# Causal latent attention plus shared and top-2 routed experts, 8192 tokens

A Trainium2 kernel in Tile, and a series of changes to it. Each change is traced through the code, then its result is given.

The first phase normalises tokens in groups of 512, projects queries, keys and values into `qT`, `kT` and `vv`, runs the shared expert into `acc_d`, and ranks each token's two experts to give slots in 143 blocks of 128. Attention then works on pairs of 128-query blocks: DVE scales and masks scores into E tiles, queued Activation exponentials run through `exps`, PE transposes the rows, and `products` accumulates into `oT` and copies the result over the used queries in `qT`. Pairs 0 to 6 run while the routing table is filled; then 72 expert steps gather tokens and write `y_d`, with the scores of pair 7 issued among the last of them; then pairs 7 to 15 run with `combine` calls that add attention, shared and routed parts into `out`. PE, DVE and Activation keep program order under `manual_schedule` from the scores of pair 0 on, and Tile supplies the semaphores and slot waits.

## The inputs

The reference program's inputs, by name, type and shape:

~~~text
L0_attn_x: float32 [2, 4096, 512]
L0_attn_W_to_kv: float32 [128, 512]
L0_attn_W_compress: float32 [64, 128]
L0_attn_ln_gamma: float32 [64]
L0_attn_ln_beta: float32 [64]
L0_attn_W_q_comp: float32 [64, 64]
L0_attn_W_kv_comp: float32 [128, 64]
L0_attn_W_comp2lat: float32 [128, 64]
L0_attn_W_out_res: float32 [512, 128]
L0_attn_b_out_res: float32 [512]
L0_ffn_router_w: float32 [16, 512]
L0_ffn_gate_w: float32 [16, 512, 256]
L0_ffn_up_w: float32 [16, 512, 256]
L0_ffn_down_w: float32 [16, 256, 512]
L0_ffn_shared_gate_w: float32 [512, 512]
L0_ffn_shared_up_w: float32 [512, 512]
L0_ffn_shared_down_w: float32 [512, 512]
~~~

## The kernel

This version passes the check below.

~~~python
from contextlib import ExitStack
import concourse.bass as bass
import concourse.tile as tile
from concourse import mybir
from concourse.masks import make_identity
from concourse._compat import with_exitstack
F32 = mybir.dt.float32
I32 = mybir.dt.int32
U32 = mybir.dt.uint32
AF = mybir.ActivationFunctionType
ALU = mybir.AluOpType
AX = mybir.AxisListType
DRAM = bass.MemoryType.DRAM
PSUM = bass.MemoryType.PSUM
SP = mybir.EngineType.SP
ORDERED = {mybir.EngineType.PE, mybir.EngineType.DVE, mybir.EngineType.Activation}
P = 128
NB, T, D = 2, 4096, 512
NTOK = NB * T
NT = NTOK // P
NG = NTOK // 512
GPB = T // 512
NPR = T // 256
NPA = 7
DC = 64
NE, FE, FS = 16, 256, 512
TOPK = 2
EPS = 1e-5
NEG = -1e30
SCALE = 1.0 / 8.0
SB = 256
NPF = -(-(NTOK * TOPK - NE * (SB - 1)) // SB)
NBLK = (NTOK * TOPK + NE * (P - 1)) // P
NSG = NBLK - 2 * NPF
NU = NPF + NSG
NSLOT = NBLK * P
WBUFS = 3
GBUFS = 6
@with_exitstack
def tile_mla_then_moe(
    ctx: ExitStack,
    tc: tile.TileContext,
    x: bass.AP,
    W_to_kv: bass.AP,
    W_compress: bass.AP,
    ln_gamma: bass.AP,
    ln_beta: bass.AP,
    W_q_comp: bass.AP,
    W_kv_comp: bass.AP,
    W_comp2lat: bass.AP,
    W_out_res: bass.AP,
    b_out_res: bass.AP,
    router_w: bass.AP,
    gate_w: bass.AP,
    up_w: bass.AP,
    down_w: bass.AP,
    shared_gate_w: bass.AP,
    shared_up_w: bass.AP,
    shared_down_w: bass.AP,
    rope: bass.AP,
    out: bass.AP,
):
    nc = tc.nc
    mm, tr = nc.tensor.matmul, nc.tensor.transpose
    V, S, G = nc.vector, nc.scalar, nc.gpsimd
    dram = ctx.enter_context(tc.tile_pool(name="dram", bufs=1, space=DRAM))
    xn_d = dram.tile([NTOK, D + TOPK], F32, name="xn_d")
    acc_d = dram.tile([NTOK, D], F32, name="acc_d")
    y_d = dram.tile([NSLOT, D], F32, name="y_d")
    ps = ctx.enter_context(tc.tile_pool(name="ps", bufs=2, space=PSUM))
    def psA(name):
        return ps.tile([P, 2, 512], F32, tag="A", name=name)
    def psB(name):
        return ps.tile([P, 512], F32, tag="B", name=name)
    def psO(name, second=False):
        return ps.tile([P, 512], F32, tag="T" if second else "O", name=name, bufs=1)
    keep = ctx.enter_context(tc.tile_pool(name="keep", bufs=1))
    def kept(shape, dtype, name):
        return keep.tile(shape, dtype, tag=name, name=name)
    ident = kept([P, P], F32, "ident")
    make_identity(nc, ident)
    eps_t = kept([P, 1], F32, "eps_t")
    G.memset(eps_t, EPS)
    mask = kept([P, 512], F32, "mask")
    G.memset(mask, 0.0)
    G.affine_select(out=mask[:, 384:512], in_=mask[:, 384:512], compare_op=ALU.is_ge, fill=NEG,
                    base=0, pattern=[[-1, P]], channel_multiplier=1)
    qT = [kept([P, 512], F32, f"qT{h}") for h in range(GPB)]
    kT = [kept([P, 512], F32, f"kT{h}") for h in range(GPB)]
    vv = [kept([P, NB, 4, DC], F32, f"vv{h}") for h in range(GPB)]
    WO = kept([P, D], F32, "WO")
    rl = kept([P, NB, 2 * NPR], F32, "rl")
    pos_all = kept([P, TOPK, NT], U32, "pos_all")
    pos = [pos_all[:, k] for k in range(TOPK)]
    table = kept([P, NBLK], U32, "table")
    choice = kept([P, NBLK], F32, "choice")
    eb = kept([1, NU], I32, "eb")
    iot = kept([P, NBLK], F32, "iot")
    G.iota(iot, pattern=[[1, NBLK]], base=0, channel_multiplier=0, allow_small_or_imprecise_dtypes=True)
    at = ctx.enter_context(tc.tile_pool(name="at", bufs=2))
    tb = ctx.enter_context(tc.tile_pool(name="rt", bufs=1))
    ones = tb.tile([P, P], F32, name="ones")
    G.memset(ones, 1.0)
    tri = tb.tile([P, P], F32, name="tri")
    G.memset(tri, 1.0)
    G.affine_select(out=tri, in_=tri, compare_op=ALU.is_gt, fill=0.0, base=0,
                    pattern=[[1, P]], channel_multiplier=-1)
    oh = [tb.tile([P, NT, NE], F32, name=f"oh{k}") for k in range(TOPK)]
    ranks = tb.tile([P, TOPK, NT], F32, name="ranks")
    rank = [ranks[:, k] for k in range(TOPK)]
    run = tb.tile([P, NE], F32, name="run0")
    G.memset(run, 0.0)
    tok = tb.tile([P, TOPK, NT], F32, name="tok")
    pid = tb.tile([P, 1], F32, name="pid")
    G.iota(pid, pattern=[[1, 1]], base=0, channel_multiplier=1, allow_small_or_imprecise_dtypes=True)
    G.iota(tok, pattern=[[1, TOPK], [TOPK * P, NT]], base=0, channel_multiplier=TOPK, allow_small_or_imprecise_dtypes=True)
    ft2 = tb.tile([P, 1], F32, name="ft2")
    code = tb.tile([P, NE], F32, name="code")
    sums = [tb.tile([P, 2, NE], F32, name=f"sums{u}") for u in range(2)]
    codes = tb.tile([P, TOPK, NT], F32, name="codes")
    lo = tb.tile([P, TOPK, NT], F32, name="lo")
    hi = tb.tile([P, TOPK, NT], F32, name="hi")
    def offsets():
        cnt_i = tb.tile([P, NE], I32, name="cnt_i")
        V.tensor_copy(cnt_i, run)
        V.tensor_scalar(cnt_i, cnt_i, SB.bit_length() - 1, None, ALU.logical_shift_right)
        fr = tb.tile([P, 2, NE], F32, name="fr")
        V.tensor_copy(fr[:, 0, :], cnt_i)
        rem = tb.tile([P, NE], F32, name="rem")
        V.scalar_tensor_tensor(rem, fr[:, 0, :], -float(SB), run, ALU.mult, ALU.add)
        V.tensor_scalar(cnt_i, rem, float(P - 1), None, ALU.add)
        V.tensor_scalar(cnt_i, cnt_i, P.bit_length() - 1, None, ALU.logical_shift_right)
        V.tensor_copy(fr[:, 1, :], cnt_i)
        ca, cb = sums
        V.tensor_copy(ca, fr)
        s = 1
        while s < NE:
            V.tensor_copy(cb[:, :, 0:s], ca[:, :, 0:s])
            V.tensor_tensor(cb[:, :, s:], ca[:, :, s:], ca[:, :, 0:NE - s], ALU.add)
            ca, cb = cb, ca
            s *= 2
        V.tensor_scalar(ft2, ca[:, 0, NE - 1:NE], 2.0, None, ALU.mult)
        exc = tb.tile([P, 2, NE], F32, name="exc")
        V.tensor_tensor(exc, ca, fr, ALU.subtract)
        V.scalar_tensor_tensor(code, fr[:, 0, :], 128.0, exc[:, 0, :], ALU.mult, ALU.add)
        off = tb.tile([P, NE], F32, name="off")
        V.scalar_tensor_tensor(off, fr[:, 0, :], -2.0, exc[:, 1, :], ALU.mult, ALU.add)
        V.tensor_scalar(off, off, ft2, None, ALU.add)
        V.scalar_tensor_tensor(code, code, 256.0, off, ALU.mult, ALU.add)
        sums[:] = [ca, cb]
    def offsets_of_tokens():
        for k in range(TOPK):
            (V if k == 0 else G).tensor_tensor(oh[k], oh[k], code.unsqueeze(1).to_broadcast([P, NT, NE]), ALU.mult)
        for k in range(TOPK):
            V.tensor_reduce(codes[:, k, :], oh[k], AX.X, ALU.add)
    def slots():
        ci = tb.tile([P, TOPK, NT], U32, name="ci")
        V.tensor_copy(ci, codes)
        part = tb.tile([P, TOPK, NT], U32, name="part")
        field = []
        for shift, bits in ((15, 7), (8, 7), (0, 8)):
            V.tensor_scalar(part, ci, shift, (1 << bits) - 1, ALU.logical_shift_right, ALU.bitwise_and)
            f_k = tb.tile([P, TOPK, NT], F32, name=f"field{shift}")
            V.tensor_copy(f_k, part)
            field.append(f_k)
        fF, fA, fB = field
        V.scalar_tensor_tensor(fF, fF, float(SB), ranks, ALU.mult, ALU.is_le)
        V.scalar_tensor_tensor(fB, fA, -2.0, fB, ALU.mult, ALU.add)
        V.tensor_tensor(fB, fB, fF, ALU.mult)
        V.scalar_tensor_tensor(fA, fA, float(SB), ranks, ALU.mult, ALU.add)
        V.scalar_tensor_tensor(fA, fB, float(P), fA, ALU.mult, ALU.add)
        V.tensor_copy(pos_all, fA)
        V.tensor_scalar(part, pos_all, P - 1, None, ALU.bitwise_and)
        V.tensor_copy(lo, part)
        V.tensor_scalar(part, pos_all, 7, None, ALU.logical_shift_right)
        V.tensor_copy(hi, part)
    def experts_of_units():
        fb = tb.tile([P, 1], F32, name="fb")
        V.tensor_scalar(fb, pid, float(NPF), None, ALU.add)
        V.scalar_tensor_tensor(fb, pid, 2.0, fb, ALU.mult, ALU.min)
        ends = tb.tile([P, 2 * NE], F32, name="ends")
        V.tensor_scalar(ends[:, 0:NE], sums[0][:, 0, :], 2.0, None, ALU.mult)
        V.tensor_scalar(ends[:, NE:], sums[0][:, 1, :], ft2, None, ALU.add)
        V.tensor_scalar(ends, ends, fb, None, ALU.is_le)
        eu = tb.tile([P, 1], F32, name="eu")
        V.tensor_reduce(eu, ends, AX.X, ALU.add)
        over = tb.tile([P, 1], F32, name="over")
        V.tensor_tensor(over, fb, ft2, ALU.is_ge)
        V.scalar_tensor_tensor(eu, over, -float(NE), eu, ALU.mult, ALU.add)
        V.tensor_scalar(eu, eu, float(NE - 1), None, ALU.min)
        return eu
    def experts_to_row(eu):
        pt = psB("pt_eu")
        tr(pt[0:1, 0:P], eu, ident)
        V.tensor_copy(eb, pt[0:1, 0:NU])
    with tc.tile_pool(name="p1w", bufs=1) as pw:
        gam = pw.tile([P, 1], F32, name="gam")
        bet = pw.tile([P, 1], F32, name="bet")
        RC = pw.tile([P, 4, NE + DC], F32, name="RC")
        Wqk = pw.tile([P, P], F32, name="Wqk")
        Wqk_r = pw.tile([P, P], F32, name="Wqk_r")
        WvT = pw.tile([P, DC], F32, name="WvT")
        b_bc = pw.tile([P, D], F32, name="b_bc")
        Wg = pw.tile([P, 4, FS], F32, name="Wg")
        Wu = pw.tile([P, 4, FS], F32, name="Wu")
        Wd = pw.tile([P, 4, D], F32, name="Wd")
        with tc.tile_pool(name="pro", bufs=1) as pro:
            rw = pro.tile([NE, D], F32, name="rw")
            S.dma_start(out=rw, in_=router_w)
            wtk = pro.tile([P, D], F32, name="wtk")
            S.dma_start(out=wtk, in_=W_to_kv)
            wcm = pro.tile([DC, P], F32, name="wcm")
            S.dma_start(out=wcm, in_=W_compress)
            wqk = pro.tile([P, 2, DC], F32, name="wqk")
            wv = pro.tile([DC, 2, DC], F32, name="wv")
            wcl = pro.tile([P, 2, DC], F32, name="wcl")
            for u in range(2):
                S.dma_start(out=wqk[0:DC, u, :], in_=W_q_comp)
                S.dma_start(out=wqk[DC:P, u, :], in_=W_kv_comp[0:DC, :])
                S.dma_start(out=wv[:, u, :], in_=W_kv_comp[DC:P, :])
                S.dma_start(out=wcl[:, u, :], in_=W_comp2lat)
                S.dma_start(out=gam[u * DC:(u + 1) * DC, :], in_=ln_gamma.unsqueeze(1))
                S.dma_start(out=bet[u * DC:(u + 1) * DC, :], in_=ln_beta.unsqueeze(1))
            wor = pro.tile([P, 4, P], F32, name="wor")
            S.dma_start(out=wor, in_=W_out_res.rearrange("(c p) l -> p c l", p=P))
            G.dma_start(out=Wg, in_=shared_gate_w.rearrange("(c p) f -> p c f", p=P))
            G.dma_start(out=Wu, in_=shared_up_w.rearrange("(c p) f -> p c f", p=P))
            G.dma_start(out=Wd, in_=shared_down_w.rearrange("(c p) f -> p c f", p=P))
            S.dma_start(out=b_bc, in_=b_out_res.partition_broadcast(P))
            pt = psB("pt_rw")
            for c in range(4):
                tr(pt[:, c * NE:(c + 1) * NE], rw[:, c * P:(c + 1) * P], ident[:NE, :NE])
            V.tensor_copy(RC[:, :, 0:NE], pt[:, 0:4 * NE].rearrange("p (c e) -> p c e", e=NE))
            pt = psB("pt_wcm")
            tr(pt[:, 0:DC], wcm, ident[:DC, :DC])
            wcmT = pro.tile([P, DC], F32, name="wcmT")
            V.tensor_copy(wcmT, pt[:, 0:DC])
            pt = psB("pt_wc")
            for c in range(4):
                mm(out=pt[:, c * DC:(c + 1) * DC], lhsT=wtk[:, c * P:(c + 1) * P], rhs=wcmT,
                   start=True, stop=True)
            V.tensor_copy(RC[:, :, NE:], pt[:, 0:4 * DC].rearrange("p (c e) -> p c e", e=DC))
            pt = psB("pt_qk")
            tr(pt[:, 0:P], wqk.rearrange("p u d -> p (u d)"), ident)
            tr(pt[:, P:P + DC], wv.rearrange("p u d -> p (u d)"), ident[:DC, :DC])
            V.tensor_copy(Wqk, pt[:, 0:P])
            V.tensor_copy(WvT, pt[:, P:P + DC])
            for h in (0, DC):
                V.tensor_scalar(Wqk_r[:, h:h + 32], Wqk[:, h + 32:h + 64], -1.0, None, ALU.mult)
                V.tensor_copy(Wqk_r[:, h + 32:h + 64], Wqk[:, h:h + 32])
            pt = psB("pt_wor")
            for c in range(4):
                tr(pt[:, c * P:(c + 1) * P], wor[:, c, :], ident)
            wsum = pro.tile([P, D], F32, name="wsum")
            V.tensor_tensor(wsum, pt, wtk, ALU.add)
            pt = psB("pt_wo")
            mm(out=pt, lhsT=wcl.rearrange("p u d -> p (u d)"), rhs=wsum, start=True, stop=True)
            V.tensor_copy(WO, pt)
        with tc.tile_pool(name="p1", bufs=2) as p1:
            def load_x(g):
                t = p1.tile([P, 4, D], F32, tag="x", name=f"x{g}")
                nc.sync.dma_start(
                    out=t, in_=x[g * 512:(g + 1) * 512, :].rearrange("(i p) d -> p i d", p=P)
                )
                return t
            def rstd_of(mv, n, name):
                r = p1.tile([P, n], F32, tag="rstd", name=name, bufs=4)
                S.activation(r, mv[:, :, 1], AF.Sqrt, bias=eps_t)
                V.reciprocal(r, r)
                return r
            def front(g, xt):
                st = p1.tile([P, 4, 6], F32, tag="st", name=f"st{g}")
                mv = p1.tile([P, 4, 2], F32, tag="mv", name=f"mv{g}")
                for i in range(4):
                    V.bn_stats(st[:, i, :], xt[:, i, :])
                    V.bn_aggr(mv[:, i, :], st[:, i, :])
                r = rstd_of(mv, 4, f"rx{g}")
                xn = p1.tile([P, 4, D + TOPK], F32, tag="xn", name=f"xn{g}")
                for i in range(4):
                    V.tensor_scalar(xn[:, i, 0:D], xt[:, i, :], mv[:, i, 0:1], r[:, i:i + 1],
                                    ALU.subtract, ALU.mult)
                G.tensor_tensor(xt, xt, b_bc.unsqueeze(1).to_broadcast([P, 4, D]), ALU.add)
                return (xn,)
            def rank_of(g, idx8):
                nonlocal run
                j = slice(g * 4, g * 4 + 4)
                idf = p1.tile([P, 4, TOPK], F32, tag="idf", name=f"idf{g}")
                V.tensor_copy(idf, idx8[:, :, 0:TOPK])
                for k in range(TOPK):
                    V.tensor_tensor(oh[k][:, j, :], iot[:, 0:NE].unsqueeze(1).to_broadcast([P, 4, NE]),
                                    idf[:, :, k:k + 1].to_broadcast([P, 4, NE]), ALU.is_equal)
                both = p1.tile([P, 4, NE], F32, tag="both", name=f"both{g}")
                G.tensor_tensor(both, oh[0][:, j, :], oh[1][:, j, :], ALU.add)
                pt = psB(f"prk{g}")
                for u, W in enumerate((tri, ones)):
                    mm(out=pt[:, u * 64:(u + 1) * 64], lhsT=W, rhs=both.rearrange("p i e -> p (i e)"),
                       start=True, stop=True)
                sl = p1.tile([P, 4, NE], F32, tag="sl", name=f"sl{g}")
                for i in range(4):
                    V.tensor_tensor(sl[:, i, :], pt[:, i * NE:(i + 1) * NE], run, ALU.add)
                    nxt = tb.tile([P, NE], F32, tag="run", name=f"run{g}_{i}", bufs=3)
                    V.tensor_tensor(nxt, pt[:, 64 + i * NE:64 + (i + 1) * NE], run, ALU.add)
                    run = nxt
                for k in range(TOPK):
                    t = p1.tile([P, 4, NE], F32, tag="rkt", name=f"rkt{g}_{k}")
                    G.tensor_tensor(t, oh[k][:, j, :], sl, ALU.mult)
                    V.tensor_reduce(rank[k][:, j], t, AX.X, ALU.add)
            def group(g, xt, xn, cn, ahead):
                xnT = p1.tile([P, 4, 512], F32, tag="xnT", name=f"xnT{g}", bufs=1)
                for c in range(4):
                    pt = psB(f"pt{g}_{c}")
                    for i in range(4):
                        tr(pt[:, i * P:(i + 1) * P], xn[:, i, c * P:(c + 1) * P], ident)
                    (S.copy if c % 2 else V.tensor_copy)(xnT[:, c, :], pt)
                plc = psO(f"plc{g}")
                lc = plc.rearrange("p (i f) -> p i f", f=P)
                for i in range(4):
                    for c in range(4):
                        mm(out=lc[:, i, 0:NE + DC], lhsT=xnT[:, c, i * P:(i + 1) * P], rhs=RC[:, c, :],
                           start=(c == 0), stop=(c == 3))
                lg = p1.tile([P, 4, NE], F32, tag="lg", name=f"lg{g}")
                V.tensor_copy(lg, lc[:, :, 0:NE])
                st = p1.tile([P, 4, 6], F32, tag="st", name=f"stc{g}")
                mv = p1.tile([P, 4, 2], F32, tag="mv", name=f"mvc{g}")
                for i in range(4):
                    V.bn_stats(st[:, i, :], lc[:, i, NE:NE + DC])
                    V.bn_aggr(mv[:, i, :], st[:, i, :])
                r = rstd_of(mv, 4, f"rc{g}")
                b = g // GPB
                for i in range(4):
                    V.tensor_scalar(cn[:, i, b, :], lc[:, i, NE:NE + DC], mv[:, i, 0:1], r[:, i:i + 1],
                                    ALU.subtract, ALU.mult)
                top8 = p1.tile([P, 4, 8], F32, tag="top8", name=f"top8{g}")
                idx8 = p1.tile([P, 4, 8], U32, tag="idx8", name=f"idx8{g}")
                for i in range(4):
                    V.max(out=top8[:, i, :], in_=lg[:, i, :])
                    V.max_index(out=idx8[:, i, :], in_max=top8[:, i, :], in_values=lg[:, i, :])
                dl = p1.tile([P, 4, 1], F32, tag="dl", name=f"dl{g}")
                V.tensor_tensor(dl, top8[:, :, 1:2], top8[:, :, 0:1], ALU.subtract)
                S.activation(dl, dl, AF.Exp)
                ww = p1.tile([P, 4, 1], F32, tag="ww", name=f"ww{g}")
                V.tensor_scalar(ww, dl, 1.0, None, ALU.add)
                V.reciprocal(ww, ww)
                V.tensor_copy(xn[:, :, D:D + 1], ww)
                V.tensor_tensor(xn[:, :, D + 1:D + 2], dl, ww, ALU.mult)
                nxt = ahead()
                nc.sync.dma_start(
                    out=xn_d[g * 512:(g + 1) * 512, :].rearrange("(i p) d -> p i d", p=P), in_=xn
                )
                hT = p1.tile([P, 4, 512], F32, tag="hT", name=f"hT{g}", bufs=1)
                for f in range(4):
                    gu = psA(f"gu{g}_{f}")
                    for u, W in enumerate((Wg, Wu)):
                        for c in range(4):
                            mm(out=gu[:, u, :], lhsT=W[:, c, f * P:(f + 1) * P], rhs=xnT[:, c, :],
                               start=(c == 0), stop=(c == 3))
                    sg = p1.tile([P, 512], F32, tag="sg", name=f"sg{g}_{f}")
                    S.activation(sg, gu[:, 0, :], AF.Silu)
                    V.tensor_tensor(hT[:, f, :], sg, gu[:, 1, :], ALU.mult)
                rank_of(g, idx8)
                ac = p1.tile([P, 4, D], F32, tag="ac", name=f"ac{g}", bufs=1)
                for i in range(4):
                    pd = psO(f"pd{g}_{i}", second=(i % 2 == 0))
                    for f in range(4):
                        mm(out=pd, lhsT=hT[:, f, i * P:(i + 1) * P], rhs=Wd[:, f, :],
                           start=(f == 0), stop=(f == 3))
                    V.tensor_tensor(ac[:, i, :], pd, xt[:, i, :], ALU.add)
                nc.sync.dma_start(
                    out=acc_d[g * 512:(g + 1) * 512, :].rearrange("(i p) d -> p i d", p=P), in_=ac
                )
                if nxt is None:
                    offsets()
                    eu.append(experts_of_units())
                    offsets_of_tokens()
                    slots()
                return nxt
            eu = []
            def project(h, cn):
                cs = p1.tile([P, 2, 512], F32, tag="cs", name=f"cs{h}")
                nc.sync.dma_start(out=cs, in_=rope[:, :, h * 512:(h + 1) * 512])
                pt = psB(f"ptc{h}")
                for i in range(4):
                    tr(pt[:, i * P:(i + 1) * P], cn[:, i].rearrange("p b d -> p (b d)"), ident)
                chT = p1.tile([P, 512], F32, tag="chT", name=f"chT{h}")
                V.tensor_scalar(chT, pt, gam, bet, ALU.mult, ALU.add)
                for w, dst in ((0, qT[h]), (DC, kT[h])):
                    qk = psA(f"qk{h}_{w}")
                    for u, W in enumerate((Wqk, Wqk_r)):
                        for b in range(NB):
                            e = slice(b * DC, (b + 1) * DC)
                            mm(out=qk[e, u, :], lhsT=W[e, w:w + DC], rhs=chT[e, :], start=True, stop=True)
                    ro = p1.tile([P, 2, 512], F32, tag="ro", name=f"ro{h}_{w}")
                    V.tensor_tensor(ro, qk, cs, ALU.mult)
                    G.tensor_tensor(dst, ro[:, 0, :], ro[:, 1, :], ALU.add)
                pv = psA(f"pv{h}")
                for i in range(4):
                    for b in range(NB):
                        e = slice(b * DC, (b + 1) * DC)
                        mm(out=pv[:, b, i * DC:(i + 1) * DC], lhsT=chT[e, i * P:(i + 1) * P],
                           rhs=WvT[e, :], start=True, stop=True)
                S.copy(vv[h].rearrange("p b i d -> p b (i d)"), pv[:, :, 0:4 * DC])
            seq = [b * GPB + h for h in range(GPB) for b in range(NB)]
            x_first = load_x(seq[0])
            cur = (x_first, *front(seq[0], x_first))
            cn = None
            for n, g in enumerate(seq):
                def ahead(n=n):
                    if n + 1 == len(seq):
                        return None
                    t = load_x(seq[n + 1])
                    return (t, *front(seq[n + 1], t))
                if g < GPB:
                    cn = p1.tile([P, 4, NB, DC], F32, tag="cn", name=f"cn{g}")
                cur = group(g, *cur, cn, ahead)
                if g >= GPB:
                    project(g - GPB, cn)
            experts_to_row(eu.pop())
    waiting = []
    def exps(n, upto=None):
        while waiting and (n > 0 or (upto is not None and any(k <= upto for k, _ in waiting))):
            waiting.pop(0)[1]()
            n -= 1
    def bank_pair(name):
        t = psA(name)
        return t[:, 0, :], t[:, 1, :]
    def score_steps(E_tile, p, banks=bank_pair):
        rows = ([], [])
        steps = []
        for i in range(2):
            qb = 2 * p + i
            n = (qb + 1) * P
            nch = (n + 511) // 512
            mx = at.tile([P, NB, 8], F32, tag="mx", name=f"mx{qb}", bufs=4)
            sm = at.tile([P, NB, 4], F32, tag="sm", name=f"sm{qb}", bufs=4)
            nb = at.tile([P, NB], F32, tag="nb", name=f"nb{qb}", bufs=4)
            def chunk(c, i=i, qb=qb, n=n, nch=nch, mx=mx, sm=sm, nb=nb):
                w = min(512, n - c * 512)
                if c % 2 == 0:
                    rows[i].append(E_tile(p, f"E{qb}_{c}"))
                E = rows[i][c // 2]
                sc = banks(f"s{qb}_{c}")
                q = qT[p // 2][:, (qb % 4) * P:(qb % 4 + 1) * P]
                for b in range(NB):
                    e = slice(b * DC, (b + 1) * DC)
                    mm(out=sc[b][:, 0:w], lhsT=q[e, :], rhs=kT[c][e, 0:w], start=True, stop=True)
                o = (c % 2) * 512
                for b in range(NB):
                    dst, m = E[:, b, o:o + w], mx[:, b, c:c + 1]
                    if c == nch - 1:
                        V.tensor_tensor_reduce(out=dst, in0=sc[b][:, 0:w], in1=mask[:, 512 - w:], scale=SCALE,
                                               scalar=NEG, op0=ALU.add, op1=ALU.max, accum_out=m)
                    else:
                        V.tensor_scalar(dst, sc[b][:, 0:w], SCALE, None, ALU.mult, ALU.max, accum_out=m)
                if c < nch - 1:
                    return
                V.tensor_reduce(nb, mx[:, :, 0:nch], AX.X, ALU.max, negate=True)
                def piece(c, b, last):
                    w = min(1024, n - c * 1024)
                    E = rows[i][c][:, b, 0:w]
                    S.activation(E, E, AF.Exp, bias=nb[:, b:b + 1], accum_out=sm[:, b, c:c + 1])
                    if last:
                        r = rl[:, :, qb]
                        V.tensor_reduce(r, sm[:, :, 0:len(rows[i])], AX.X, ALU.add)
                        V.reciprocal(r, r)
                for c in range(len(rows[i])):
                    for b in range(NB):
                        last = c == len(rows[i]) - 1 and b == NB - 1
                        waiting.append(((p, c), lambda c=c, b=b, last=last: piece(c, b, last)))
            for c in range(nch):
                steps.append(lambda c=c, chunk=chunk: chunk(c))
        return rows, steps
    def attention(E_tile, first, last, rows, extras, alternate, E_read=lambda t: None):
        late = []
        def products(p, oT, eTs, n):
            for j, (eT, q0) in eTs:
                for b in range(NB):
                    mm(out=oT[b * DC:(b + 1) * DC, q0:256], lhsT=vv[j // 4][:, b, j % 4, :],
                       rhs=eT[:, b, q0:], start=(j == 0), stop=(j == n - 1))
            if eTs[-1][0] == n - 1:
                V.tensor_copy(qT[p // 2][:, (p % 2) * 256:(p % 2 + 1) * 256], oT[:, 0:256])
        for p in range(first, last):
            nxt, steps = score_steps(E_tile, p + 1) if p + 1 < last else (None, [])
            oT = psO(f"oT{p}", alternate and p % 2 == 1)
            more = extras(p)
            n, M = 2 * p + 2, p + 1
            early = max(1, M - 2)
            for m in range(M):
                exps(0, (p, (2 * m + 1) // 8))
                eTs = []
                for u in range(2):
                    j = 2 * m + u
                    i0 = 1 if j == n - 1 else 0
                    pt = psB(f"et{p}_{j}")
                    for b in range(NB):
                        for i in range(i0, 2):
                            tr(pt[:, b * 256 + i * P:b * 256 + (i + 1) * P],
                               rows[i][j // 8][:, b, (j % 8) * P:(j % 8 + 1) * P], ident)
                    if j % 8 == 7 or j == n - 1:
                        for i in range(2):
                            E_read(rows[i][j // 8])
                    eT = at.tile([P, NB, 256], F32, tag="eT", name=f"eT{p}_{j}", bufs=5)
                    (V.tensor_copy if u == 1 and alternate and m % 3 == 0 else S.copy)(
                        eT[:, :, i0 * P:], pt.rearrange("p (b q) -> p b q", b=NB)[:, :, i0 * P:])
                    eTs.append((j, (eT, i0 * P)))
                for f in more[len(more) * m // M:len(more) * (m + 1) // M]:
                    f()
                if m < early:
                    for f in steps[len(steps) * m // early:len(steps) * (m + 1) // early]:
                        f()
                exps(2)
                if late:
                    late.pop()()
                late.append(lambda p=p, oT=oT, eTs=eTs, n=n: products(p, oT, eTs, n))
            rows = nxt
        late.pop()()
    ring_k = ctx.enter_context(tc.tile_pool(name="rk", bufs=4))
    on_way = tc.tile_pool(name="wx", bufs=1)
    wx = on_way.__enter__()
    ring_a = tc.tile_pool(name="ra", bufs=4)
    ra_ = ring_a.__enter__()
    def E_of(pool, name):
        return pool.tile([P, NB, 1024], F32, tag="E", name=name)
    def E_first(p, name):
        return E_of(ring_k if p % 2 or p == 0 else ra_, name)
    assert NPA % 2 == 1
    in_order = tc.manual_schedule(engines=ORDERED)
    in_order.__enter__()
    rows, todo = score_steps(E_first, 0)
    for f in todo:
        f()
    exps(9)
    ptab = psO("ptab", second=True)
    def fill_table(n):
        j, k = n // TOPK * 4, n % TOPK
        ol = ra_.tile([P, 4, P], F32, tag="ol", name=f"ol{n}", bufs=3)
        V.tensor_tensor(ol, iot[:, 0:P].unsqueeze(1).to_broadcast([P, 4, P]),
                        lo[:, k, j:j + 4].unsqueeze(2).to_broadcast([P, 4, P]), ALU.is_equal)
        oht = ra_.tile([P, 4, NBLK], F32, tag="oht", name=f"oht{n}", bufs=3)
        V.tensor_tensor(oht, iot.unsqueeze(1).to_broadcast([P, 4, NBLK]),
                        hi[:, k, j:j + 4].unsqueeze(2).to_broadcast([P, 4, NBLK]), ALU.is_equal)
        G.tensor_tensor(oht, oht, tok[:, k, j:j + 4].unsqueeze(2).to_broadcast([P, 4, NBLK]), ALU.mult)
        tabled.append((ol, oht))
    tabled = []
    fills = NT // 4 * TOPK
    def add_table(n):
        ol, oht = tabled[n]
        for i in range(4):
            mm(out=ptab[:, 0:NBLK], lhsT=ol[:, i, :], rhs=oht[:, i, :], start=(n == 0 and i == 0),
               stop=(n == fills - 1 and i == 3))
    units = []
    for n in range(NPF):
        units.append((n, [2 * n, 2 * n + 1]))
        if n < NSG:
            units.append((NPF + n, [2 * NPF + n]))
    flow = [(u, blk) for u, blks in units for blk in blks]
    steps2 = [flow[n:n + 2] for n in range(0, len(flow), 2)]
    weights = {}
    gathered = {}
    def fetch(u):
        e = nc.values_load(
            eb[0:1, u:u + 1], engines=[SP], min_val=0, max_val=NE - 1,
            skip_runtime_bounds_check_because="a count of at most 16 flags, held to 15 on the chip",
        )
        k = len(weights) % (WBUFS + 1)
        pool, bufs = (wx, WBUFS) if k < WBUFS else (ex, 1)
        wgu = pool.tile([P, 4, 2 * FE], F32, tag="wgu", name=f"wgu{u}", bufs=bufs)
        wdn = pool.tile([P, 2, D], F32, tag="wdn", name=f"wdn{u}", bufs=bufs)
        nc.sync.dma_start(
            out=wgu[:, :, 0:FE],
            in_=gate_w[bass.ds(e, 1), :, :].rearrange("e (c p) f -> p (e c) f", p=P))
        nc.sync.dma_start(
            out=wgu[:, :, FE:],
            in_=up_w[bass.ds(e, 1), :, :].rearrange("e (c p) f -> p (e c) f", p=P))
        nc.sync.dma_start(
            out=wdn,
            in_=down_w[bass.ds(e, 1), :, :].rearrange("e (c p) f -> p (e c) f", p=P))
        weights[u] = wgu, wdn
    def fetch_for(t, upto=NU):
        todo = steps2[t] if upto == NU else units[:upto]
        for u, _ in todo:
            if u not in weights:
                fetch(u)
    def gather_for(t):
        for _, n in steps2[t] if t < len(steps2) else []:
            x_n = wx.tile([P, D + TOPK], F32, tag="xg", name=f"xg{n}", bufs=GBUFS)
            G.indirect_dma_start(
                out=x_n, out_offset=None, in_=xn_d,
                in_offset=bass.IndirectOffsetOnAxis(ap=table[:, n:n + 1], axis=0))
            gathered[n] = x_n
    def table_done():
        both = tb.tile([P, NBLK], U32, name="both")
        V.tensor_copy(both, ptab[:, 0:NBLK])
        V.tensor_scalar(table, both, 1, None, ALU.logical_shift_right)
        V.tensor_scalar(both, both, 1, None, ALU.bitwise_and)
        V.tensor_copy(choice, both)
    filling = [lambda: fill_table(0), lambda: fill_table(1), lambda: fetch_for(0, WBUFS)]
    for n in range(fills):
        if n + 2 < fills:
            filling.append(lambda n=n: fill_table(n + 2))
        filling.append(lambda n=n: add_table(n))
    filling += [table_done, lambda: [gather_for(t) for t in range(GBUFS // 2)]]
    macros = NPA * (NPA + 1) // 2 - NPA
    def fill(p):
        k = len(filling)
        done = p * (p + 1) // 2
        return filling[k * done // macros:k * (done + p + 1) // macros]
    attention(E_first, 0, NPA, rows, fill, False)
    ring_a.__exit__(None, None, None)
    with tc.tile_pool(name="ex", bufs=2) as ex:
        fetch_for(1)
        xts = {}
        acts = {}
        slot_w = {}
        def x_T(t):
            xt = ex.tile([P, 2, 4, P], F32, tag="xt", name=f"xt{t}")
            for v, (_, n) in enumerate(steps2[t]):
                x_n = gathered.pop(n)
                pt = psB(f"pxt{n}")
                for c in range(4):
                    tr(pt[:, c * P:(c + 1) * P], x_n[:, c * P:(c + 1) * P], ident)
                V.tensor_copy(xt[:, v].rearrange("p c t -> p (c t)"), pt)
                w = ex.tile([P, 1], F32, tag="sw", name=f"sw{n}", bufs=10)
                V.tensor_tensor(w, x_n[:, D + 1:D + 2], x_n[:, D:D + 1], ALU.subtract)
                V.scalar_tensor_tensor(w, w, choice[:, n:n + 1], x_n[:, D:D + 1], ALU.mult, ALU.add)
                slot_w[n] = w
            xts[t] = xt
        def gate_up(t):
            xt = xts.pop(t)
            pg = psA(f"pg{t}")
            h = ex.tile([P, 2, FE], F32, tag="h", name=f"eh{t}")
            for v, (u, n) in enumerate(steps2[t]):
                for c in range(4):
                    mm(out=pg[:, v, :], lhsT=xt[:, v, c, :], rhs=weights[u][0][:, c, :],
                       start=(c == 0), stop=(c == 3))
            for v, (_, n) in enumerate(steps2[t]):
                sg = ex.tile([P, FE], F32, tag="sg", name=f"esg{n}")
                S.activation(sg, pg[:, v, 0:FE], AF.Silu)
                V.tensor_tensor(h[:, v, :], sg, pg[:, v, FE:], ALU.mult)
            acts[t] = h
        def h_T(t):
            h = acts[t]
            w = len(steps2[t])
            pt = psO(f"pht{t}", second=(t % 2 == 1))
            for v in range(w):
                for c in range(2):
                    k = v * 2 + c
                    tr(pt[:, k * P:(k + 1) * P], h[:, v, c * P:(c + 1) * P], ident)
            hT = ex.tile([P, 4, P], F32, tag="ehT", name=f"ehT{t}")
            V.tensor_copy(hT[:, 0:2 * w].rearrange("p c t -> p (c t)"), pt[:, 0:w * FE])
            acts[t] = hT
        def down(t):
            hT = acts.pop(t)
            py = psA(f"py{t}")
            for v, (u, n) in enumerate(steps2[t]):
                for c in range(2):
                    mm(out=py[:, v, :], lhsT=hT[:, v * 2 + c, :], rhs=weights[u][1][:, c, :],
                       start=(c == 0), stop=(c == 1))
            for v, (_, n) in enumerate(steps2[t]):
                y = ex.tile([P, D], F32, tag="y", name=f"y{n}", bufs=4)
                S.activation(y, py[:, v, :], AF.Copy, scale=slot_w.pop(n))
                S.dma_start(out=y_d[n * P:(n + 1) * P, :], in_=y)
        rows, todo = score_steps(E_first, NPA, lambda name: [psB(f"{name}_{b}") for b in range(NB)])
        half = len(todo) // 2
        t0 = len(steps2) - 6 - len(todo)
        for t in range(2):
            x_T(t)
        for t in range(len(steps2) + 1):
            if t < len(steps2):
                fetch_for(min(t + 2, len(steps2) - 1))
                if t:
                    gather_for(t - 1 + GBUFS // 2)
                gate_up(t)
            if t0 <= t < t0 + len(todo):
                todo[t - t0]()
            if t:
                down(t - 1)
            if t >= t0 + half:
                exps(1)
            if t + 2 < len(steps2):
                x_T(t + 2)
            if t < len(steps2):
                h_T(t)
    on_way.__exit__(None, None, None)
    rb_ = ctx.enter_context(tc.tile_pool(name="rb", bufs=8))
    fin = ctx.enter_context(tc.tile_pool(name="fin", bufs=2))
    live = []
    def E_rest(p, name):
        pool = rb_ if sum(t[0] is rb_ for t in live) < 8 else ring_k
        t = E_of(pool, name)
        live.append((pool, t))
        return t
    def E_read(t):
        live[:] = [e for e in live if e[1] is not t]
    parts = {}
    def load_parts(p):
        if p >= NPR:
            return
        tiles = {}
        for i in range(2):
            for b in range(NB):
                j = b * (NT // NB) + 2 * p + i
                t = fin.tile([P, D], F32, tag="ac", name=f"fac{j}", bufs=12)
                nc.sync.dma_start(out=t, in_=acc_d[j * P:(j + 1) * P, :])
                tiles[i, b] = j, t
        for k in range(TOPK):
            for j, t in tiles.values():
                G.indirect_dma_start(
                    out=t, out_offset=None, in_=y_d,
                    in_offset=bass.IndirectOffsetOnAxis(ap=pos[k][:, j:j + 1], axis=0),
                    compute_op=ALU.add)
        parts[p] = tiles
    def combine(p, i):
        if i == 0:
            load_parts(p + 2)
        qb = 2 * p + i
        po = psA(f"po{qb}")
        for b in range(NB):
            e = slice(b * DC, (b + 1) * DC)
            mm(out=po[:, b, :], lhsT=qT[p // 2][e, (qb % 4) * P:(qb % 4 + 1) * P], rhs=WO[e, :],
               start=True, stop=True)
        for b in range(NB):
            j, a = parts[p][i, b]
            V.scalar_tensor_tensor(a, po[:, b, :], rl[:, b, qb:qb + 1], a, ALU.mult, ALU.add)
            nc.sync.dma_start(out=out[j * P:(j + 1) * P, :], in_=a)
    due = {}
    for c in range(NPR - 1):
        for i in range(2):
            due[6 + 7 * c + 3 * i] = (c, i)
    ends = {p: (p + 1) * (p + 2) // 2 - NPA * (NPA + 1) // 2 for p in range(NPA, NPR)}
    assert all(7 * c + 6 >= ends.get(c, 0) for c in range(NPR - 1)) and max(due) < ends[NPR - 1]
    def sums_of(p):
        first = ends[p] - (p + 1)
        return [lambda x=x: combine(*due[x]) if x in due else None for x in range(first, ends[p])]
    live += [(ring_k, t) for r in rows for t in r]
    for p in range(2):
        load_parts(p)
    attention(E_rest, NPA, NPR, rows, sums_of, True, E_read)
    for i in range(2):
        combine(NPR - 1, i)
    in_order.__exit__(None, None, None)
_INS = [
    'L0_attn_x', 'L0_attn_W_to_kv', 'L0_attn_W_compress', 'L0_attn_ln_gamma', 'L0_attn_ln_beta',
    'L0_attn_W_q_comp', 'L0_attn_W_kv_comp', 'L0_attn_W_comp2lat', 'L0_attn_W_out_res',
    'L0_attn_b_out_res', 'L0_ffn_router_w', 'L0_ffn_gate_w', 'L0_ffn_up_w', 'L0_ffn_down_w',
    'L0_ffn_shared_gate_w', 'L0_ffn_shared_up_w', 'L0_ffn_shared_down_w',
]
def _rope():
    import numpy as np
    inv = (np.float32(1.0) / np.float32(10000.0) ** (np.arange(0, DC, 2, dtype=np.float32) / np.float32(DC))).astype(np.float32)
    f = np.arange(T, dtype=np.float32)[None, :] * inv[:, None]
    c, s = np.cos(f), np.sin(f)
    return np.ascontiguousarray(np.stack([np.tile(c, (4, 1)), np.tile(s, (4, 1))], axis=1).astype(np.float32))
def kernel(**inputs):
    import numpy as np
    import concourse.bacc as bacc
    from concourse.bass_utils import run_bass_kernel_spmd as run
    nc = bacc.Bacc("TRN2", target_bir_lowering=False, num_devices=1)
    given = {name: np.ascontiguousarray(inputs[name]) for name in _INS}
    shape = given['L0_attn_x'].shape
    given['L0_attn_x'] = given['L0_attn_x'].reshape(NTOK, D)
    given['rope'] = _rope()
    arrays, args = {}, []
    for name, a in given.items():
        arrays[f"in_{name}_dram"] = a
        args.append(nc.dram_tensor(f"in_{name}_dram", a.shape, mybir.dt.from_np(a.dtype), kind="ExternalInput").ap())
    args.append(nc.dram_tensor("out_0_dram", (NTOK, D), F32, kind="ExternalOutput").ap())
    with tile.TileContext(nc) as tc:
        tile_mla_then_moe(tc, *args)
    r = run(nc, [arrays], core_ids=[0])
    return r.results[0]["out_0_dram"].reshape(shape)
~~~

## The check

Each version is built for the chip and then run in the instruction-level simulator with its race detector on. The run must end, and the outputs must be finite and agree with the reference within bounds. A version can fail by a data race (a PSUM bank conflict among them), a semaphore race, a deadlock, NaN or inf, wrong values, a read of memory that it has not written, or a refusal by the build. The simulator fills memory that was never written with NaN and refuses most reads of bytes that still belong to an earlier tile. Tile gives a tile its slot at its first write; tiles of one tag take their slots in the order in which the code first writes them, while other ready work may be reordered; a deadlock over slots is found when the kernel is built.

## Change 1, to the kernel above

~~~diff
--- before.py
+++ after.py
@@ -722,21 +722,22 @@
             j, a = parts[p][i, b]
             V.scalar_tensor_tensor(a, po[:, b, :], rl[:, b, qb:qb + 1], a, ALU.mult, ALU.add)
             nc.sync.dma_start(out=out[j * P:(j + 1) * P, :], in_=a)
-    due = {}
-    for c in range(NPR - 1):
-        for i in range(2):
-            due[6 + 7 * c + 3 * i] = (c, i)
-    ends = {p: (p + 1) * (p + 2) // 2 - NPA * (NPA + 1) // 2 for p in range(NPA, NPR)}
-    assert all(7 * c + 6 >= ends.get(c, 0) for c in range(NPR - 1)) and max(due) < ends[NPR - 1]
+    done = list(range(NPA))
     def sums_of(p):
-        first = ends[p] - (p + 1)
-        return [lambda x=x: combine(*due[x]) if x in due else None for x in range(first, ends[p])]
+        steps = [lambda: None] * 6 if p == NPA else []
+        for _ in range(1 if p == NPA else 2):
+            if done:
+                c = done.pop(0)
+                steps += [lambda c=c, i=i: combine(c, i) for i in range(2)]
+        done.append(p)
+        return steps
     live += [(ring_k, t) for r in rows for t in r]
     for p in range(2):
         load_parts(p)
     attention(E_rest, NPA, NPR, rows, sums_of, True, E_read)
-    for i in range(2):
-        combine(NPR - 1, i)
+    for c in done:
+        for i in range(2):
+            combine(c, i)
     in_order.__exit__(None, None, None)
 _INS = [
     'L0_attn_x', 'L0_attn_W_to_kv', 'L0_attn_W_compress', 'L0_attn_ln_gamma', 'L0_attn_ln_beta',
~~~

The change replaces the `due`/`ends` table that spaces `combine` calls over the second `attention` with a first-in, first-out list, `done`, drained by `sums_of` and emptied after the loop. Two things are to be checked: whether every `combine(c, i)` is issued after `products` has written the columns of `qT[c // 2]` that it reads, and whether `load_parts` always precedes its `combine` within the twelve `ac` slots.

`sums_of(p)` appends `p` to `done` only after popping, so `combine(c, i)` comes in pair `c + 1` or later. The copy into `qT[c // 2]` sits in the last `products` of pair `c`, issued by `late.pop()()` in turn 0 of pair `c + 1`, after that turn's slice of `more`. In pairs 8 to 15 `more` has 4 or 2 entries against `M` of 9 to 16, so the slice at `m = 0` is empty; in pair 7 it holds one `lambda: None`. Pairs 6 and 15 are closed by a call's final `late.pop()()`. Every copy is issued before its reads, and Tile keeps the dependency.

The pops give 0; 1, 2; 3, 4; 5, 6; 7, 8; 9, 10; 11, 12; 13; 14, and 15 follows the loop: each pair once, ascending. `combine(c, 0)` calls `load_parts(c + 2)`, and pairs 0 and 1 are loaded beforehand, so `parts[c]` exists. Four tiles a pair fill 12 slots with three pairs; loading `c + 2` reuses those of `c - 1`, whose stores `combine(c - 1, i)` already issued.

Verdict: it passes the check.

Result: the version passed the check.

## Change 2, to the kernel above

~~~diff
--- before.py
+++ after.py
@@ -674,8 +674,8 @@
                 todo[t - t0]()
             if t:
                 down(t - 1)
-            if t >= t0 + half:
-                exps(1)
+            if t == t0 + half or t == t0 + len(todo):
+                exps(99)
             if t + 2 < len(steps2):
                 x_T(t + 2)
             if t < len(steps2):
~~~

The change replaces one `exps(1)` per late expert step with two `exps(99)` calls, at `t0 + half` and `t0 + len(todo)`. Two things are to be checked: whether every exponential piece of pair `NPA` is queued in `waiting` and run before `attention` transposes its rows, and whether the in-order Activation stream, with these pieces grouped, still lets the `pg`, `py` and score banks come free.

`len(steps2)` is 72 and `todo` has 8 entries, four chunks for each of query blocks 14 and 15, so `t0` is 58 and the two calls fall at `t` = 62 and 66. Block 14's last chunk runs at 61 and queues 4 pieces, two E tiles times two batches; block 15's runs at 65 and queues 4 more. `exps(99)` goes on `while waiting`, so it empties the list at 62 and again at 66, and the loop reaches 72. All eight pieces are issued before `attention` transposes pair 7.

A piece is an `AF.Exp` in place on an E tile, with scores and `nb` that DVE wrote in chunks issued earlier; it takes no PSUM slot. The score banks, tag B, are read by DVE alone. At 62 and 66 `gate_up(t)` and `down(t - 1)` have issued their Activation reads of `pg` and `py` ahead of the group, so both tag A slots come free without it. The DVE sum behind each fourth piece waits only on pieces already issued. Every wait points backwards in one issue order, and no circle can close.

Verdict: it passes the check.

Result: the version passed the check.

## Change 3, to the kernel above

~~~diff
--- before.py
+++ after.py
@@ -469,48 +469,89 @@
             for c in range(nch):
                 steps.append(lambda c=c, chunk=chunk: chunk(c))
         return rows, steps
-    def attention(E_tile, first, last, rows, extras, alternate, E_read=lambda t: None):
+    H = P // 2
+    PLACES = {
+        1: (((0, 0),), ((0, 1),)),
+        2: (((0, 0), (1, 0)), ((0, 1), (1, 1))),
+        3: (((0, 0), (1, 0)), ((0, 1), (2, 1)), ((1, 1), (2, 0))),
+    }
+    def attention(E_tile, first, last, rows, extras, at_once, pool, E_read=lambda t: None):
         late = []
-        def products(p, oT, eTs, n):
-            for j, (eT, q0) in eTs:
+        def turn(p, js, n, copy):
+            places = PLACES[len(js)]
+            banks = [psB(f"et{p}_{js[0]}_{k}") if k < 2 else psO(f"et{p}_{js[0]}_{k}", True)
+                     for k in range(len(places))]
+            at_ = {uh: (k, x * 256) for k, pl in enumerate(places) for x, uh in enumerate(pl)}
+            eT = pool.tile([P, at_once, 2, NB, 2, H], F32, tag="eT", name=f"eT{p}_{js[0]}", bufs=2)
+            for u, j in enumerate(js):
                 for b in range(NB):
-                    mm(out=oT[b * DC:(b + 1) * DC, q0:256], lhsT=vv[j // 4][:, b, j % 4, :],
-                       rhs=eT[:, b, q0:], start=(j == 0), stop=(j == n - 1))
-            if eTs[-1][0] == n - 1:
-                V.tensor_copy(qT[p // 2][:, (p % 2) * 256:(p % 2 + 1) * 256], oT[:, 0:256])
+                    for i in range(1 if j == n - 1 else 0, 2):
+                        for h in range(2):
+                            k, o = at_[u, h]
+                            o += (b * 2 + i) * H
+                            e = slice(h * H, (h + 1) * H)
+                            tr(banks[k][:, o:o + H],
+                               rows[i][j // 8][e, b, (j % 8) * P:(j % 8 + 1) * P], ident[e, e])
+            for k, pl in enumerate(places):
+                whole = [x for x, (u, _) in enumerate(pl) if js[u] != n - 1]
+                if len(whole) == 2:
+                    (u0, h0), (u1, h1) = pl
+                    a, z = u0 * 2 + h0, u1 * 2 + h1
+                    dst = eT.rearrange("p u h b i q -> p (u h) (b i q)")[:, a:z + 1:z - a, :]
+                    copy(k, dst, banks[k].rearrange("p (x c) -> p x c", x=2))
+                    continue
+                for x, (u, h) in enumerate(pl):
+                    i0 = 0 if x in whole else 1
+                    src = banks[k][:, x * 256:(x + 1) * 256].rearrange("p (b i q) -> p b i q", b=NB, i=2)
+                    if i0:
+                        copy(k, eT[:, u, h, :, 1, :], src[:, :, 1, :])
+                    else:
+                        copy(k, eT[:, u, h].rearrange("p b i q -> p (b i q)"),
+                             banks[k][:, x * 256:(x + 1) * 256])
+            return eT
+        def products(p, oT, js, eT, n):
+            for u, j in enumerate(js):
+                i0 = 1 if j == n - 1 else 0
+                for b in range(NB):
+                    o = oT[b * DC:(b + 1) * DC, 0:256].rearrange("d (h i q) -> d h i q", h=2, i=2)
+                    e = eT[:, u, :, b]
+                    if i0:
+                        o, e = o[:, :, 1], e[:, :, 1]
+                    else:
+                        o, e = oT[b * DC:(b + 1) * DC, 0:256], e.rearrange("p h i q -> p h (i q)")
+                    mm(out=o, lhsT=vv[j // 4][:, b, j % 4, :], rhs=e, start=(j == 0), stop=(j == n - 1))
+            if js[-1] == n - 1:
+                V.tensor_copy(
+                    qT[p // 2][:, (p % 2) * 256:(p % 2 + 1) * 256].rearrange("d (i h q) -> d i h q", i=2, h=2),
+                    oT[:, 0:256].rearrange("d (h i q) -> d i h q", h=2, i=2))
         for p in range(first, last):
             nxt, steps = score_steps(E_tile, p + 1) if p + 1 < last else (None, [])
-            oT = psO(f"oT{p}", alternate and p % 2 == 1)
+            oT = psO(f"oT{p}")
             more = extras(p)
-            n, M = 2 * p + 2, p + 1
+            n = 2 * p + 2
+            M = -(-n // at_once)
+            cuts = [n * m // M for m in range(M + 1)]
             early = max(1, M - 2)
             for m in range(M):
-                exps(0, (p, (2 * m + 1) // 8))
-                eTs = []
-                for u in range(2):
-                    j = 2 * m + u
-                    i0 = 1 if j == n - 1 else 0
-                    pt = psB(f"et{p}_{j}")
-                    for b in range(NB):
-                        for i in range(i0, 2):
-                            tr(pt[:, b * 256 + i * P:b * 256 + (i + 1) * P],
-                               rows[i][j // 8][:, b, (j % 8) * P:(j % 8 + 1) * P], ident)
+                js = list(range(cuts[m], cuts[m + 1]))
+                exps(0, (p, js[-1] // 8))
+                def copy(k, dst, src, m=m):
+                    (V.tensor_copy if at_once == 3 and k == 1 and m % 2 == 0 else S.copy)(dst, src)
+                eT = turn(p, js, n, copy)
+                for j in js:
                     if j % 8 == 7 or j == n - 1:
                         for i in range(2):
                             E_read(rows[i][j // 8])
-                    eT = at.tile([P, NB, 256], F32, tag="eT", name=f"eT{p}_{j}", bufs=5)
-                    (V.tensor_copy if u == 1 and alternate and m % 3 == 0 else S.copy)(
-                        eT[:, :, i0 * P:], pt.rearrange("p (b q) -> p b q", b=NB)[:, :, i0 * P:])
-                    eTs.append((j, (eT, i0 * P)))
                 for f in more[len(more) * m // M:len(more) * (m + 1) // M]:
-                    f()
+                    if f:
+                        f()
                 if m < early:
                     for f in steps[len(steps) * m // early:len(steps) * (m + 1) // early]:
                         f()
-                exps(2)
+                exps(at_once)
                 if late:
                     late.pop()()
-                late.append(lambda p=p, oT=oT, eTs=eTs, n=n: products(p, oT, eTs, n))
+                late.append(lambda p=p, oT=oT, js=js, eT=eT, n=n: products(p, oT, js, eT, n))
             rows = nxt
         late.pop()()
     ring_k = ctx.enter_context(tc.tile_pool(name="rk", bufs=4))
@@ -604,7 +645,7 @@
         k = len(filling)
         done = p * (p + 1) // 2
         return filling[k * done // macros:k * (done + p + 1) // macros]
-    attention(E_first, 0, NPA, rows, fill, False)
+    attention(E_first, 0, NPA, rows, fill, 2, ra_)
     ring_a.__exit__(None, None, None)
     with tc.tile_pool(name="ex", bufs=2) as ex:
         fetch_for(1)
@@ -734,7 +775,7 @@
     live += [(ring_k, t) for r in rows for t in r]
     for p in range(2):
         load_parts(p)
-    attention(E_rest, NPA, NPR, rows, sums_of, True, E_read)
+    attention(E_rest, NPA, NPR, rows, sums_of, 3, fin, E_read)
     for i in range(2):
         combine(NPR - 1, i)
     in_order.__exit__(None, None, None)
~~~

The change transposes score blocks in 64-partition halves, two or three key blocks per turn, into `eT` tiles with two slots taken from `ra_`, then `fin`. Two things are to be checked: whether `products` reads each `eT` before its slot is rewritten and its pool fits beside those open, and whether the `PLACES` banks, strided copies and `oT` column order return each query to its place.

`late` holds one closure: the copies of turn `m + 1` reuse the `eT` slot of turn `m - 1`, whose `products` were issued at the end of turn `m`. Two slots suffice. Taken out of `at`, the tiles bring `ra` to 52.75 KiB where about 56 are free, and with 12 KiB more in `fin` the last pools total under 204 KiB. The first place holds.

With two blocks each entry of `PLACES` keeps one half per bank. In pair 7 `n` is 16 and `M` is 6, so `cuts` begins 0, 2, 5, and the second turn takes blocks 2, 3, 4. Its third place, `((1, 1), (2, 0))`, mixes halves. The last transpose of `u` = 1 reads partitions 64 to 127 and writes columns 192 to 255; the next, `u` = 2 with `h` = 0, reads partitions 0 to 63 and writes columns 256 to 319.

They are neighbours on PE, from different row tiles, and both write all 128 partitions of one bank. Issue order alone separates them. The Trainium skill's PSUM page says row tiles cannot access one bank together and software must synchronise them. The two writes race.

Verdict: it fails with a data race.

Result: the version failed with a data race.

~~~text
PsumBankConflict: PSUM bank conflict (core 0): PE WRITE(et7_2_2_10457) and the earlier PE WRITE(et7_2_2_10457) both use PSUM bank 7, partitions 0-31, and nothing orders them: the earlier instruction is PE instruction #3981 and engine PE is only synchronized with PE instructions through #3961. PSUM collision: two Tensor Engine matmuls from different row tiles (stationary operands at SBUF partitions 64 and 0, tiling mode 64x128) write the same PSUM bank quadrant (partitions 0-127 and 0-127) without ordering. The PE array runs different row tiles of one tiling mode concurrently; on trn2 this is NRT error 1004 (PSUM_COLLISION) at 4 or more fp32 columns per matmul and silently wrong sums at 1-2 columns. Order the two with a semaphore wait, or put them on different banks. (neuron-cc's scheduler fences such pairs, in a pass concourse does not run; Tile serializes the accesses to each PSUM bank.)
[cut]
~~~

## Change 4, to the kernel above

~~~diff
--- before.py
+++ after.py
@@ -469,48 +469,89 @@
             for c in range(nch):
                 steps.append(lambda c=c, chunk=chunk: chunk(c))
         return rows, steps
-    def attention(E_tile, first, last, rows, extras, alternate, E_read=lambda t: None):
+    H = P // 2
+    PLACES = {
+        1: (((0, 0),), ((0, 1),)),
+        2: (((0, 0), (1, 0)), ((0, 1), (1, 1))),
+        3: (((0, 0), (1, 0)), ((0, 1), (2, 1)), ((1, 1), (2, 0))),
+    }
+    def attention(E_tile, first, last, rows, extras, at_once, E_read=lambda t: None):
         late = []
-        def products(p, oT, eTs, n):
-            for j, (eT, q0) in eTs:
+        def turn(p, js, n, copy):
+            places = PLACES[len(js)]
+            banks = [psB(f"et{p}_{js[0]}_{k}") if k < 2 else psO(f"et{p}_{js[0]}_{k}", True)
+                     for k in range(len(places))]
+            at_ = {uh: (k, x * 256) for k, pl in enumerate(places) for x, uh in enumerate(pl)}
+            eT = at.tile([P, at_once, 2, NB, 2, H], F32, tag="eT", name=f"eT{p}_{js[0]}", bufs=3)
+            for u, j in enumerate(js):
                 for b in range(NB):
-                    mm(out=oT[b * DC:(b + 1) * DC, q0:256], lhsT=vv[j // 4][:, b, j % 4, :],
-                       rhs=eT[:, b, q0:], start=(j == 0), stop=(j == n - 1))
-            if eTs[-1][0] == n - 1:
-                V.tensor_copy(qT[p // 2][:, (p % 2) * 256:(p % 2 + 1) * 256], oT[:, 0:256])
+                    for i in range(1 if j == n - 1 else 0, 2):
+                        for h in range(2):
+                            k, o = at_[u, h]
+                            o += (b * 2 + i) * H
+                            e = slice(h * H, (h + 1) * H)
+                            tr(banks[k][:, o:o + H],
+                               rows[i][j // 8][e, b, (j % 8) * P:(j % 8 + 1) * P], ident[e, e])
+            for k, pl in enumerate(places):
+                whole = [x for x, (u, _) in enumerate(pl) if js[u] != n - 1]
+                if len(whole) == 2:
+                    (u0, h0), (u1, h1) = pl
+                    a, z = u0 * 2 + h0, u1 * 2 + h1
+                    dst = eT.rearrange("p u h b i q -> p (u h) (b i q)")[:, a:z + 1:z - a, :]
+                    copy(k, dst, banks[k].rearrange("p (x c) -> p x c", x=2))
+                    continue
+                for x, (u, h) in enumerate(pl):
+                    i0 = 0 if x in whole else 1
+                    src = banks[k][:, x * 256:(x + 1) * 256].rearrange("p (b i q) -> p b i q", b=NB, i=2)
+                    if i0:
+                        copy(k, eT[:, u, h, :, 1, :], src[:, :, 1, :])
+                    else:
+                        copy(k, eT[:, u, h].rearrange("p b i q -> p (b i q)"),
+                             banks[k][:, x * 256:(x + 1) * 256])
+            return eT
+        def products(p, oT, js, eT, n):
+            for u, j in enumerate(js):
+                i0 = 1 if j == n - 1 else 0
+                for b in range(NB):
+                    o = oT[b * DC:(b + 1) * DC, 0:256].rearrange("d (h i q) -> d h i q", h=2, i=2)
+                    e = eT[:, u, :, b]
+                    if i0:
+                        o, e = o[:, :, 1], e[:, :, 1]
+                    else:
+                        o, e = oT[b * DC:(b + 1) * DC, 0:256], e.rearrange("p h i q -> p h (i q)")
+                    mm(out=o, lhsT=vv[j // 4][:, b, j % 4, :], rhs=e, start=(j == 0), stop=(j == n - 1))
+            if js[-1] == n - 1:
+                V.tensor_copy(
+                    qT[p // 2][:, (p % 2) * 256:(p % 2 + 1) * 256].rearrange("d (i h q) -> d i h q", i=2, h=2),
+                    oT[:, 0:256].rearrange("d (h i q) -> d i h q", h=2, i=2))
         for p in range(first, last):
             nxt, steps = score_steps(E_tile, p + 1) if p + 1 < last else (None, [])
-            oT = psO(f"oT{p}", alternate and p % 2 == 1)
+            oT = psO(f"oT{p}")
             more = extras(p)
-            n, M = 2 * p + 2, p + 1
+            n = 2 * p + 2
+            M = -(-n // at_once)
+            cuts = [n * m // M for m in range(M + 1)]
             early = max(1, M - 2)
             for m in range(M):
-                exps(0, (p, (2 * m + 1) // 8))
-                eTs = []
-                for u in range(2):
-                    j = 2 * m + u
-                    i0 = 1 if j == n - 1 else 0
-                    pt = psB(f"et{p}_{j}")
-                    for b in range(NB):
-                        for i in range(i0, 2):
-                            tr(pt[:, b * 256 + i * P:b * 256 + (i + 1) * P],
-                               rows[i][j // 8][:, b, (j % 8) * P:(j % 8 + 1) * P], ident)
+                js = list(range(cuts[m], cuts[m + 1]))
+                exps(0, (p, js[-1] // 8))
+                def copy(k, dst, src, m=m):
+                    (V.tensor_copy if at_once == 3 and k == 1 and m % 2 == 0 else S.copy)(dst, src)
+                eT = turn(p, js, n, copy)
+                for j in js:
                     if j % 8 == 7 or j == n - 1:
                         for i in range(2):
                             E_read(rows[i][j // 8])
-                    eT = at.tile([P, NB, 256], F32, tag="eT", name=f"eT{p}_{j}", bufs=5)
-                    (V.tensor_copy if u == 1 and alternate and m % 3 == 0 else S.copy)(
-                        eT[:, :, i0 * P:], pt.rearrange("p (b q) -> p b q", b=NB)[:, :, i0 * P:])
-                    eTs.append((j, (eT, i0 * P)))
                 for f in more[len(more) * m // M:len(more) * (m + 1) // M]:
-                    f()
+                    if f:
+                        f()
                 if m < early:
                     for f in steps[len(steps) * m // early:len(steps) * (m + 1) // early]:
                         f()
-                exps(2)
+                exps(at_once)
                 if late:
                     late.pop()()
-                late.append(lambda p=p, oT=oT, eTs=eTs, n=n: products(p, oT, eTs, n))
+                late.append(lambda p=p, oT=oT, js=js, eT=eT, n=n: products(p, oT, js, eT, n))
             rows = nxt
         late.pop()()
     ring_k = ctx.enter_context(tc.tile_pool(name="rk", bufs=4))
@@ -604,7 +645,7 @@
         k = len(filling)
         done = p * (p + 1) // 2
         return filling[k * done // macros:k * (done + p + 1) // macros]
-    attention(E_first, 0, NPA, rows, fill, False)
+    attention(E_first, 0, NPA, rows, fill, 2)
     ring_a.__exit__(None, None, None)
     with tc.tile_pool(name="ex", bufs=2) as ex:
         fetch_for(1)
@@ -734,7 +775,7 @@
     live += [(ring_k, t) for r in rows for t in r]
     for p in range(2):
         load_parts(p)
-    attention(E_rest, NPA, NPR, rows, sums_of, True, E_read)
+    attention(E_rest, NPA, NPR, rows, sums_of, 3, E_read)
     for i in range(2):
         combine(NPR - 1, i)
     in_order.__exit__(None, None, None)
~~~

The change transposes score blocks in 64-partition halves, two or three key blocks per turn, into `eT` tiles with three slots in the long-lived pool `at`. Two things are to be checked: whether the half-block order written through `PLACES` into `eT` and `oT` is undone in the copy to `qT`, and whether `at`, sized for the largest `eT`, fits in SBUF beside every pool open with it.

In `turn` the 256 columns of place `(u, h)` run over `b`, `i` and 64 queries, and the slice `a:z + 1:z - a` sends them to row `u * 2 + h` of `eT`: rows 0 and 2, 1 and 5, or 3 and 4 where the turn has three whole blocks. `products` lays `oT` out as `(h i q)`; the copy to `qT` reads that order and writes `(i h q)`. Each query returns to its column.

At `at_once` 3 an `eT` tile is 6 KiB per partition, so three slots take 18 KiB where five of 2 KiB stood, and `at` is 18.5 KiB. When `ra` opens, `keep` (55.3), `rt` (15.8), `at`, `rk` (32) and `wx` (48.2) hold 169.9 KiB. The Trainium skill's SBUF page gives about 208 KiB usable, which leaves about 38. `ra` wants four E tiles of 8 KiB, three `ol` of 2 and three `oht` of 2.25: 44.75 KiB.

`PLACES[3]` also puts both row halves into one bank, `((1, 1), (2, 0))`, a race between PE writes. That needs a run to show; the pool is refused while the kernel is built.

Verdict: the build refuses it.

Result: the version was refused by the build.

~~~text
ValueError: Not enough space for pool "ra" with 44.75 kb per partition, max_allocated=0 in MemoryType.SB. There was 37.96875 kb per partition left
  Pool allocated at kernel.py:561
  line 809, in kernel: tile_mla_then_moe(tc, *args)
~~~

## Change 5, to the kernel above

~~~diff
--- before.py
+++ after.py
@@ -661,7 +661,7 @@
                 S.dma_start(out=y_d[n * P:(n + 1) * P, :], in_=y)
         rows, todo = score_steps(E_first, NPA, lambda name: [psB(f"{name}_{b}") for b in range(NB)])
         half = len(todo) // 2
-        t0 = len(steps2) - 6 - len(todo)
+        t0 = len(steps2) - 2 - len(todo)
         for t in range(2):
             x_T(t)
         for t in range(len(steps2) + 1):
~~~

The change starts the score steps for pair `NPA` four expert steps later, by setting `t0` to `len(steps2) - 2 - len(todo)`. Two things are to be checked: whether every entry of `todo` is still issued before the expert loop ends, and whether any piece still in `waiting` after the loop runs before `attention` transposes its E tile and `combine` reads its `rl` column.

`len(steps2)` is 72 and `todo` holds 8 chunks, so `t0` becomes 62 and `todo[t - t0]()` is called for `t` = 62 to 69. The loop is `range(len(steps2) + 1)`, which reaches 72, and the call stands outside `if t < len(steps2)`. All eight chunks are issued, each freeing its two tag B banks through DVE reads placed before `x_T(t + 2)`.

Block 14's last chunk, at 65, queues 4 pieces and block 15's, at 69, queues 4. `exps(1)` runs for `t` = 66 to 72, seven times, so one piece stays: tile 1, batch 1 of block 15, key `(7, 1)`, which also writes `rl[:, :, 15]`. In turn 0 of pair 7 `exps(0, (7, 0))` passes over it, and `exps(2)` at the end of that turn runs it. Tile 1 is first transposed at `j` = 8, in turn 4.

Its E tile in `rk`, and its `nb` and `sm` in `at`, belong to pools still open. `combine(7, 1)` is `due[58]`, and pair 12 covers 50 to 62, so the column is written five pairs before it is read.

Verdict: it passes the check.

Result: the version passed the check.
